# A change to a kernel

A Trainium2 kernel in raw Bass. Each change is traced through the code before it is run; then its result is given, and at the end why.

## The inputs

From the reference program:

~~~python
kernel_name = 'mk_vit_tower_cls_d1_tok_img768_r4_6041c1'
~~~

The reference program's inputs, by name, type and shape:

~~~text
x: float32 [32, 3, 112, 112]
cls_tok: float32 [1, 1, 192]
L0_tok_pl_w: float32 [192, 3, 16, 16]
L0_tok_pl_b: float32 [192]
L0_tok_pl_dw: float32 [192, 1, 3, 3]
L0_tok_pl_pw: float32 [192, 192, 1, 1]
L0_tok_pl_pwb: float32 [192]
L0_tok_pg_w1: float32 [192, 768, 1, 1]
L0_tok_pg_b1: float32 [192]
L0_tok_pg_dw: float32 [192, 1, 3, 3]
L0_tok_pg_pw: float32 [192, 192, 1, 1]
L0_tok_pg_pwb: float32 [192]
L0_tok_pg_w2: float32 [192, 192, 1, 1]
L0_tok_pg_b2: float32 [192]
L0_tok_alpha: float32 [1, 192, 1, 1]
L0_tok_f1_dw: float32 [192, 1, 3, 3]
L0_tok_f1_pw: float32 [192, 192, 1, 1]
L0_tok_f1_pwb: float32 [192]
L0_tok_f2_dw: float32 [192, 1, 3, 3]
L0_tok_f2_pw: float32 [192, 192, 1, 1]
L0_tok_f2_pwb: float32 [192]
L0_tok_f3_dw: float32 [192, 1, 3, 3]
L0_tok_f3_pw: float32 [192, 192, 1, 1]
L0_tok_f3_pwb: float32 [192]
L0_tok_ln_g: float32 [192]
L0_tok_ln_b: float32 [192]
L0_tok_cls: float32 [1, 1, 192]
L0_attn_w_qkv: float32 [192, 576]
L0_attn_w_out: float32 [192, 192]
L0_ffn_moe0_W1: float32 [192, 768]
L0_ffn_moe0_b1: float32 [768]
L0_ffn_moe0_W2: float32 [768, 192]
L0_ffn_moe0_b2: float32 [192]
L0_ffn_A1_W: float32 [5, 192, 768]
L0_ffn_A1_b: float32 [5, 768]
L0_ffn_A2_W: float32 [5, 768, 192]
L0_ffn_A2_b: float32 [5, 192]
L0_ffn_G_W: float32 [6, 192, 2]
L0_ffn_mids: int32 [64]
~~~

## The kernel

This version passes the check below. Parts that the changes do not touch are left out, as marked.

~~~python
from contextlib import ExitStack
import numpy as np
import concourse.bass as bass
from concourse import mybir
from concourse.alu_op_type import AluOpType as ALU
F32 = mybir.dt.float32
ACT = mybir.ActivationFunctionType
AXX = mybir.AxisListType.X
B, CIN, IMG, PATCH, D = 32, 3, 112, 16, 192
G = IMG // PATCH
NTOK = G * G
S = NTOK + 2
# ... lines 13 to 15 left out
DA, DB = 128, D - 128
NCH, CI = 4, 8
CT = NTOK * CI
NPAIR = NCH // 2
HD = D // 2
NH, DH = 12, 16
HP = NH // 2
NG, GI = 8, 4
NT = B // 2
ROWS = 64
NMAIN = S - 6
# ... lines 27 to 42 left out
LAYERS = ("loc", "g", "w2", "f1", "f2", "f3")
LW = 2 * D + 128
def vit_tower(nc, x, plw, w1k, had, pww, vec, bcw, cst, wqk, wout, mw1, mw2, a1, a2, gw, out_main, out_cls, h2x):
    ctx = ExitStack()
    with ctx:
        def sb(name, cols, parts=128):
            return ctx.enter_context(nc.sbuf_tensor(name, [parts, cols], F32))
        def sem(name):
            return ctx.enter_context(nc.semaphore(name))
        xreg = sb("xreg", NCH * KC * CT)
        wereg = sb("wereg", 2 * GI * HP * S)
        hadreg = sb("hadreg", CIN * 2 * D + 2 * PIX)
        gelreg = sb("gelreg", 2 * NCH * CT)
        dwreg = sb("dwreg", 2 * NCH * CT)
        mixreg = sb("mixreg", 2 * NCH * CT)
        locreg = sb("locreg", 12 * CT)
        g2reg = sb("g2reg", 6 * CT)
        cureg = sb("cureg", 6 * CT)
        tapreg = sb("tapreg", 6 * CT)
# ... lines 62 to 66 left out
        PW = sb("PW", len(LAYERS) * LW)
# ... lines 68 to 72 left out
        WE = wereg[:, 0:KC * 2 * D].rearrange("p (k n) -> p k n", k=KC)
# ... lines 74 to 76 left out
        DWA = dwreg[:, :].rearrange("p (b c n) -> p b c n", b=2, c=NCH)
        GM = mixreg[:, 0:NCH * CT].rearrange("p (c n) -> p c n", c=NCH)
        DWM = mixreg[:, NCH * CT:2 * NCH * CT].rearrange("p (c n) -> p c n", c=NCH)
        def six(reg, i=0):
            return reg[:, i * 6 * CT:(i + 1) * 6 * CT].rearrange("p (u n) -> p u n", u=6)
# ... lines 82 to 96 left out
        HE = [g2reg[:, i * HC * 2 * HD:(i + 1) * HC * 2 * HD].rearrange("p (c r n) -> p c r n", c=HC, r=2)
              for i in range(2)]
        low = locreg[:, 6 * CT:12 * CT]
        HIDT = low[:, 0:HC * GI * ROWS].rearrange("p (c i j) -> p c i j", c=HC, i=GI)
        KV = low[:, HC * GI * ROWS:HC * GI * ROWS + GI * 2 * HP * 17].rearrange("p (i h d) -> p i h d", i=GI, d=17)
# ... lines 102 to 128 left out
        PSUM = ctx.enter_context(nc.psum_tensor("PSUM", [128, 8, 512], F32))
# ... lines 130 to 133 left out
        acc_done = sem("acc_done")
        acc_read = sem("acc_read")
        centre = sem("centre")
        tap = sem("tap")
        fused = sem("fused")
        tanh_done, gate_step = sem("tanh_done"), sem("gate_step")
        d3_zero, d3_ready, t3_ready = sem("d3_zero"), sem("d3_ready"), sem("t3_ready")
# ... lines 141 to 155 left out
        pt_done, pt_lo, pt_hi, av_done, rden, o_ready = (
            sem("pt_done"), sem("pt_lo"), sem("pt_hi"), sem("av_done"), sem("rden"), sem("o_ready"))
        ot_done, ot_ready, proj_done, h2_ready, h2b_ready = (
            sem("ot_done"), sem("ot_ready"), sem("proj_done"), sem("h2_ready"), sem("h2b_ready"))
        t2_done, x2_ready, tok_ready = sem("t2_done"), sem("x2_ready"), sem("tok_ready")
        f1_done, gelu_done, f2_done, y_ready, y_free = (
            sem("f1_done"), sem("gelu_done"), sem("f2_done"), sem("y_ready"), sem("y_free"))
        h2x_stored, hc_loaded, gate_done, gate_max, gate_exp, gate_dve = (
            sem("h2x_stored"), sem("hc_loaded"), sem("gate_done"), sem("gate_max"), sem("gate_exp"), sem("gate_dve"))
# ... lines 165 to 172 stand in the diff
        for st in STEPS:
            first_unit[st] = _n
            _n += UNITS[st[0]]
        NUNITS = _n
        LAST = first_unit[STEPS[-1]]
        LAST_BANKS = (6, 7, 6, 7)
        DW = [("dw", 0), ("dw", 1), ("dw", 2), ("dw", 3), ("f1", 0), ("f1", 1), ("f2", 0), ("f2", 1), ("f3", 0), ("f3", 1)]
        dw_at = {b: i for i, b in enumerate(DW)}
        def on_pe(b):
            return ("p" + b[0][1:], b[1]) in STEPS
        def batch_units(b):
            kind, i = b
            if kind == "dw":
                return [(GA[:, 0, i, :], DWA[:, 0, i, :], "dw_loc"), (GA[:, 1, i, :], DWA[:, 1, i, :], "dw_g"),
                        (GM[:, i, :], DWM[:, i, :], "dw_mixed")]
            units = (2 * i, 2 * i + 1) if on_pe(b) else (2 * i, 2 * i + 1, 4 + i)
            return [(CUR[:, u, :], TAP[:, u, :], kind + ("_P" if u >= 4 else "_A")) for u in units]
        def centres_done(b):
            return sum(len(batch_units(c)) for c in DW[:dw_at[b] + 1])
        def taps_done(b):
            return 8 * centres_done(b)
# ... lines 194 to 199 left out
        nfused = {("w2", 0): 3, ("w2", 1): 6, ("f2", 0): 9, ("f2", 1): 12}
        def units_of_pair(i):
            return (2 * i, 2 * i + 1, 4 + i)
        def bank_of(n):
            return n % 8 if n < LAST else LAST_BANKS[n - LAST]
        def bank(n, cols, parts=slice(0, 128)):
            return PSUM[parts, bank_of(n), 0:cols]
        def times(g, k, c=0):
            return k * g + c
        def wait(eng, s, value):
            if not isinstance(value, int) or value > 0:
                eng.wait_ge(s, value)
        @block.sync
        def _(sp):
            sp.dma_start(HAD, had).then_inc(ld_had, 16)
            sp.dma_start(W1K, w1k).then_inc(ld_had, 16)
            sp.dma_start(WE[:, :, 0:DA], plw[:, :, 0:DA]).then_inc(ld_plw, 16)
            sp.dma_start(WE[:, :, 2 * DA:2 * DA + DB], plw[:, :, DA:D]).then_inc(ld_plw, 16)
# ... lines 218 to 230 left out
            sp.wait_ge(acc_done, first_unit[("p3", NPAIR - 1)] + 1)
# ... lines 232 to 251 left out
        def _(pe):
            def mm(out, lhsT, rhs, start, stop):
                return nc.tensor.matmul(out, lhsT, rhs, start=start, stop=stop)
            def free_bank(n):
                if 8 <= n < LAST:
                    pe.wait_ge(acc_read, n - 7)
                elif n >= LAST + 2:
                    pe.wait_ge(acc_read, n - 1)
            def haar_weights():
                pe.wait_ge(ld_had, 32)
                for j, (m, c0, nco) in enumerate(((0, 0, 2), (0, 2, 1), (1, 0, 2), (1, 2, 1))):
                    for h in range(2):
                        last = mm(bank(j, nco * D), HAD[:, h, m * 128:(m + 1) * 128],
                                  W1K[:, h, c0:c0 + nco, :], h == 0, h == 1)
                    last.then_inc(acc_done, 1)
            def embed(c):
                n = first_unit[("e", c)]
# ... lines 269 to 271 left out
                for j, w0 in enumerate((0, DA, 2 * DA)):
                    if c == 0 and j == 1:
                        pe.wait_ge(acc_read, 4)
                    free_bank(n + j)
                    for k in range(KC):
                        last = mm(bank(n + j, CT), WE[:, k, w0:w0 + 128], X[:, c, k, :], k == 0, k == KC - 1)
                    last.then_inc(acc_done, 1)
            def pointwise(layer, i):
                w = LAYERS.index(layer) * LW
                wa, wb, wd = PW[:, w:w + D], PW[:, w + D:w + 2 * D], PW[:, w + 2 * D:w + 2 * D + 128]
                n = first_unit[(layer, i)]
                if layer in ("loc", "g"):
                    pe.wait_ge(tap, taps_done(("dw", 2 * i + 1)))
                    b = ("loc", "g").index(layer)
                    half = slice(DB * b, DB * b + DB)
                    a_in = [DWA[:, b, 2 * i + j, :] for j in range(2)]
                    b_in = [(half, DWM[half, 2 * i + j, :]) for j in range(2)]
                else:
                    if layer == "w2":
                        pe.wait_ge(acc_read, first_unit[("g", i)] + 3)
# ... lines 292 to 319 stand in the diff
                free_bank(n)
                pe.wait_ge(dg_ready, layer)
                if layer == 2:
                    pe.wait_ge(acc_read, first_unit[("f1", i)] + 3)
                else:
                    pe.wait_ge(fused, nfused[("w2" if layer == 1 else "f2", i)])
                src, acc = CUR[:, 4 + i, :], bank(n, CT)
                mm(acc, DG[:, layer - 1, 4, :], src, True, False)
                for j, (dy, dx) in enumerate(SHIFTS):
                    last = mm(shifted(acc, dy, dx, False), DG[:, layer - 1, (dy + 1) * 3 + dx + 1, :],
                              shifted(src, dy, dx, True), False, j == len(SHIFTS) - 1)
                last.then_inc(acc_done, 1)
            def f3_tiles(i, q):
                w = LAYERS.index("f3") * LW
                wa, wb = PW[:, w:w + D], PW[:, w + D:w + 2 * D]
                n = first_unit[("f3", i)]
                free_bank(n + q)
                pe.wait_ge(d3_ready, 2 * i + q // 2 + 1)
                pe.wait_ge(acc_read, first_unit[("p3", i)] + 1)
                for u in range(2):
                    t = 8 * i + 2 * q + u
                    half = slice(DB * (q // 2), DB * (q // 2) + DB)
                    at = (8 * i + 2 * (t % 4)) * ROWS
                    out = PSUM[:, bank_of(n + q), u * D:(u + 1) * D]
                    mm(out, D3A[:, 2 * t * ROWS:(2 * t + 2) * ROWS], wa, True, False)
                    last = mm(out, D3P[half, at:at + 2 * ROWS], wb[half, :], False, True)
                last.then_inc(acc_done, 1)
            def step(kind, i):
                if kind == "w":
                    haar_weights()
                elif kind == "e":
                    embed(i)
                elif kind == "f3":
                    for q in range(4):
                        f3_tiles(i, q)
# ... lines 355 to 361 stand in the diff
                step(*st)
            def halves(n, cols):
                return PSUM[0:HD, n, 0:2 * cols].rearrange("p (k n) -> p k n", k=2)
            def transpose_in(src, n):
                out = halves(n, 2 * 128)
                for u in range(2):
                    for k in range(2):
                        last = nc.tensor.transpose(out[:, k, u * 128:(u + 1) * 128],
                                                   src[:, u * D + k * HD:u * D + (k + 1) * HD], IDN)
# ... lines 371 to 379 left out
            def q_or_k(g, which):
# ... lines 381 to 384 left out
                for m in range(2):
                    for k in range(2):
                        last = mm(out[:, m, :], WQK[:, (k * 4 + which * 2 + m) * HD:(k * 4 + which * 2 + m + 1) * HD],
                                  XT[:, k * GI * S:(k + 1) * GI * S], k == 0, k == 1)
                last.then_inc((q_done, k_done)[which], 1)
            def kt(g):
# ... lines 391 to 393 left out
                for n in range(2):
                    for i in range(2):
                        for k in range(2):
                            last = nc.tensor.transpose(PSUM[:, 4 + n, i * D + k * HD:i * D + (k + 1) * HD],
                                                       KT2[:, k * GI + 2 * n + i, :, :], IDN[0:HD, 0:HD])
                    last.then_inc(kt_done, 1)
            def scores(g, u):
# ... lines 401 to 403 left out
                for k in range(2):
                    for e in range(2):
                        last = mm(PSUM[ROWS * e:ROWS * e + ROWS, 2 + k, 0:HP * S], QT[:, k, 2 * u + e, :],
                                  BD[:, k, 2 * u + e, :, :], True, True)
                last.then_inc(s_done, 1)
            def transpose_probs(g, u):
# ... lines 410 to 415 left out
                for a in range(HP):
                    last = nc.tensor.transpose(PSUM[:, 4 + a // 3, (a % 3) * 128:(a % 3 + 1) * 128],
                                               P[:, u, 2 * a:2 * a + 2, :], IDN)
                last.then_inc(pt_done, 1)
            def attend(g, u, ahead):
                wait(pe, pt_lo, times(g, 2, u + 1))
                wait(pe, pt_hi, times(g, 2, u + 1))
                if u == 0 and ahead:
                    wait(pe, q_ready, times(g, 1, 2))
                elif u == 0:
# ... lines 426 to 428 left out
                for a in range(HP):
                    for e in range(2):
                        last = mm(PSUM[ROWS * e:ROWS * e + ROWS, 0, a * 34:(a + 1) * 34],
                                  PT[:, a, ROWS * e:ROWS * e + ROWS], KV[:, 2 * u + e, 2 * a:2 * a + 2, :], True, True)
                last.then_inc(av_done, 1)
            def transpose_out(g, u, ahead):
                wait(pe, o_ready, times(g, 2, u + 1))
                if u == 0 and ahead:
                    wait(pe, k_ready, times(g, 1, 2))
                n = 1 - u
                for k in range(2):
                    last = nc.tensor.transpose(PSUM[0:HD, n, k * 128:(k + 1) * 128], OTOK[:, k * HD:(k + 1) * HD], IDN)
                last.then_inc(ot_done, 1)
            def project(g, u):
# ... lines 443 to 445 left out
                for k in range(2):
                    last = mm(PSUM[:, 1, 0:D], OT[:, k * 128:(k + 1) * 128], WOUT[:, k * D:(k + 1) * D], k == 0, k == 1)
                last.then_inc(proj_done, 1)
            def ffn_up(g, j):
# ... lines 450 to 452 left out
                elif j == 1:
# ... lines 454 to 457 left out
                for c in (2 * j, 2 * j + 1):
                    for k in range(2):
                        last = mm(PSUM[:, 6 + j % 2, (c % 2) * GI * NMAIN:(c % 2 + 1) * GI * NMAIN],
# ... lines 461 to 463 left out
            def ffn_down(g, u):
                if u == 0:
                    wait(pe, gelu_done, times(g, 3, 3))
                for c in range(HC):
                    last = mm(PSUM[:, 7, u * D:(u + 1) * D], HIDT[:, c, 2 * u:2 * u + 2, :],
                              MW2[:, c * D:(c + 1) * D], c == 0, c == HC - 1)
                if u == 1:
                    last.then_inc(f2_done, 1)
            def body(g, ahead, ffn, down):
                scores(g, 0)
                if ahead:
# ... lines 475 to 480 stand in the diff
                    f3_tiles(NPAIR - 1, 0)
                scores(g, 1)
# ... lines 483 to 488 stand in the diff
                    f3_tiles(NPAIR - 1, 1)
                transpose_probs(g, 0)
                if ahead:
                    q_or_k(g + 1, 1)
                attend(g, 0, ahead)
                transpose_probs(g, 1)
                if ffn:
                    ffn_up(g - 1, 2)
                else:
                    f3_tiles(NPAIR - 1, 2)
                transpose_out(g, 0, ahead)
                attend(g, 1, ahead)
                if ahead:
                    kt(g + 1)
                project(g, 0)
# ... lines 504 to 511 stand in the diff
            pe.wait_ge(ld_moe, 32)
            pe.wait_ge(acc_read, LAST)
            t1(0)
            q_or_k(0, 0)
            q_or_k(0, 1)
# ... lines 517 to 523 stand in the diff
            body(NG - 1, False, True, True)
            ffn_down(NG - 2, 1)
            t2(NG - 1)
            ffn_up(NG - 1, 0)
            ffn_up(NG - 1, 1)
            ffn_up(NG - 1, 2)
            pe.wait_ge(tok_ready, NG)
            pe.wait_ge(ld_gw, 16)
            gwv = GW[:, :].rearrange("p (k r a n) -> p k r a n", k=2, r=2, a=3)
            for r in range(2):
                for a in range(3):
                    for k in range(2):
                        last = mm(PSUM[B * a:B * a + B, 0, 2 * r:2 * r + 2], TOKv[:, k, r, a, :], gwv[:, k, r, a, :],
# ... lines 537 to 540 left out
            def second_layer(r):
# ... lines 542 to 545 left out
                for c in range(HC):
                    last = mm(PSUM[0:96, 0, r * D:(r + 1) * D], HE[0][:, c, r, :], a2v[:, c, 3 + r, :], c == 0, c == HC - 1)
                if r == 1:
                    last.then_inc(e2_done, 1)
            for n, (a, c0, c1) in enumerate(((0, 0, 6), (1, 0, 6), (2, 0, 6), (3, 0, 3), (3, 3, 6), (4, 0, 3), (4, 3, 6))):
# ... lines 551 to 554 left out
                for c in range(c0, c1):
                    for k in range(2):
                        rhs = TOKv[:, k, :, a, :] if a < 3 else TOKv[:, k, a - 3, :, :]
                        last = mm(PSUM[:, nb, (c - c0) * w:(c - c0 + 1) * w],
# ... lines 559 to 562 left out
                elif n in (4, 6):
                    second_layer(n // 2 - 2)
            pe.wait_ge(e1_read, 7)
            for r in range(2):
                for c in range(HC):
                    for a in range(3):
                        last = mm(PSUM[B * a:B * a + B, 3 + r, 0:D], HE[1][:, c, r, B * a:B * a + B],
                                  a2v[:, c, a, :], c == 0, c == HC - 1)
                last.then_inc(e2_done, 1)
        @block.scalar
# ... lines 573 to 580 stand in the diff
                    read(j)
                    src = bank(j, nco * D).rearrange("p (c o) -> p c o", o=D)
                    dst = WE[:, 2 * c0 + m:2 * (c0 + nco - 1) + m + 1:2, :]
                    nc.scalar.activation(dst[:, :, DA:2 * DA], src[:, :, 0:DA], ACT.Copy)
                    nc.scalar.activation(dst[:, :, 2 * DA + DB:], src[:, :, DA:D], ACT.Copy).then_inc(acc_read, 1)
            def embed_evict(c):
                n = first_unit[("e", c)]
                for j, (dst, bias) in enumerate(((GA[:, 0, c, :], "bias_loc"), (GA[:, 1, c, :], "bias_g"),
# ... lines 589 to 596 stand in the diff
                    part = "_P" if j == 2 else "_A"
                    p = (j == 2)
                    read(n + j)
                    src = bank(n + j, CT)
                    if layer == "loc":
                        nc.scalar.activation(LOC[:, u, :], src, ACT.Identity, bias=v("plb" + part))
                        if i == 0 and j == 0:
                            act.wait_ge(gate_step, 8)
                        nc.scalar.activation(LM[:, u, :], src, ACT.Identity, bias=TH[:, 8 + p:9 + p],
                                             scale=TH[:, 4 + p:5 + p]).then_inc(acc_read, 1)
                    elif layer == "g":
                        nc.scalar.activation(G2[:, u, :], src, ACT.Gelu, bias=v("pgb" + part)).then_inc(acc_read, 1)
                    elif layer == "w2":
                        nc.scalar.activation(CUR[:, u, :], src, ACT.Copy, scale=TH[:, 2 + p:3 + p]).then_inc(acc_read, 1)
                    else:
                        nc.scalar.activation(CUR[:, u, :], src, ACT.Relu, bias=v(layer + "b" + part)).then_inc(acc_read, 1)
            def by_image(src, dst):
                s = src.rearrange("p (t i) -> p i t", i=CI)
                d = dst.rearrange("p (i r) -> p i r", r=ROWS)
                nc.scalar.activation(d[:, :, 0:NMAIN], s[:, :, 4:NTOK], ACT.Copy)
                return nc.scalar.activation(d[:, :, NMAIN:NTOK], s[:, :, 0:4], ACT.Copy)
            def d3(i):
                act.wait_ge(tap, taps_done(("f3", i)))
# ... lines 620 to 623 left out
            def depthwise_evict(layer, i):
                n = first_unit[("p%d" % layer, i)]
                read(n)
                if layer == 3:
                    act.wait_ge(d3_zero, 1)
                    by_image(bank(n, CT), D3P[:, i * CI * ROWS:(i + 1) * CI * ROWS]).then_inc(acc_read, 1)
                else:
                    nc.scalar.activation(TAP[:, 4 + i, :], bank(n, CT), ACT.Copy).then_inc(acc_read, 1)
            def f3_evict(i, q):
                n = first_unit[("f3", i)] + q
                read(n)
                nc.scalar.activation(T3[:, (4 * i + q) * 2 * D:(4 * i + q + 1) * 2 * D], bank(n, 2 * D),
                                     ACT.Copy).then_inc(acc_read, 1)
            act.wait_ge(ld_vec, 16)
            a0 = VEC["alpha_A"][0]
            nc.scalar.activation(TH[:, 0:2], V[:, a0:a0 + 2], ACT.Tanh).then_inc(tanh_done, 1)
            act.wait_ge(ld_plw, 32)
            haar_evict()
# ... lines 642 to 666 stand in the diff
                f3_evict(0, q)
            depthwise_evict(3, 1)
            def halves(n, cols):
                return PSUM[0:HD, n, 0:2 * cols].rearrange("p (k n) -> p k n", k=2)
            def xt(g):
                wait(act, t1_done, times(g, 1, 1))
                src = PSUM[0:HD, 1, :].rearrange("p (m j) -> p m j", j=ROWS)
                wait(act, k_done, times(g, 1))
                nc.scalar.activation(XT[:, :].rearrange("p (m j) -> p m j", j=S), src[:, :, 0:S], ACT.Copy).then_inc(xt_ready, 1)
            def x2t(g):
# ... lines 677 to 679 left out
                nc.scalar.activation(X2T[:, :], PSUM[0:HD, 0, :], ACT.Copy).then_inc(x2_ready, 1)
            def qt(g):
                wait(act, q_done, times(g, 1, 1))
                wait(act, s_done, times(g, 2))
                nc.scalar.activation(QT[:, :, :, 0:S].rearrange("p k i j -> p (k i) j"),
                                     PSUM[0:HD, 0, 0:2 * GI * S].rearrange("p (m j) -> p m j", j=S), ACT.Copy).then_inc(q_ready, 1)
            def kt2(g):
# ... lines 687 to 689 left out
                src = PSUM[0:HD, 1, 0:2 * GI * S].rearrange("p (m o j) -> p m o j", o=1, j=S)
                nc.scalar.activation(KT2[:, :, :, 0:S], src.to_broadcast([HD, 2 * GI, 2, S]), ACT.Copy).then_inc(k_ready, 1)
            def kv(g):
                for n in range(2):
                    wait(act, kt_done, times(g, 2, n + 1))
                    wait(act, av_done, times(g, 2))
                    for r in range(2):
                        half = slice(ROWS * r, ROWS * r + ROWS)
                        for i in range(2):
                            src = PSUM[half, 4 + n, i * D:(i + 1) * D].rearrange("p (a d) -> p a d", d=2 * DH)
                            dst = KV[half, 2 * n + i, r:NH:2, 0:DH]
                            last = nc.scalar.activation(dst, src[:, :, r * DH:(r + 1) * DH], ACT.Copy)
# ... lines 702 to 705 left out
            def probs_lo(g, u):
                wait(act, pt_done, times(g, 2, u + 1))
                wait(act, av_done, times(g, 2, u))
                nc.scalar.activation(PT[:, 0:3, :].rearrange("p a i -> p (a i)"), PSUM[:, 4, 0:384], ACT.Copy).then_inc(pt_lo, 1)
            def ot(g, u):
                wait(act, ot_done, times(g, 2, u + 1))
                wait(act, proj_done, times(g, 2, u))
                nc.scalar.activation(OT[:, :], PSUM[0:HD, 1 - u, 0:256], ACT.Copy).then_inc(ot_ready, 1)
            def gelus(g, j):
                wait(act, f1_done, times(g, 3, j + 1))
                wait(act, f2_done, times(g, 1))
                for c in (2 * j, 2 * j + 1):
                    src = PSUM[:, 6 + j % 2, (c % 2) * GI * NMAIN:(c % 2 + 1) * GI * NMAIN].rearrange("p (i j) -> p i j", j=NMAIN)
                    last = nc.scalar.activation(HIDT[:, c, :, 0:NMAIN], src, ACT.Gelu, bias=v("moe_b1", c))
# ... lines 720 to 729 stand in the diff
                    f3_evict(NPAIR - 1, 0)
                if ahead:
                    qt(g + 1)
                exps(g, 1)
                load_table(ACT.Gelu)
                if not ffn:
                    f3_evict(NPAIR - 1, 1)
                probs_lo(g, 0)
                if ffn:
                    gelus(g - 1, 0)
                if ahead:
                    kt2(g + 1)
                if ffn:
                    gelus(g - 1, 1)
                probs_lo(g, 1)
                if ffn:
                    gelus(g - 1, 2)
                else:
                    f3_evict(NPAIR - 1, 2)
                ot(g, 0)
                if ahead:
# ... lines 751 to 758 stand in the diff
            kt2(0)
# ... lines 760 to 766 stand in the diff
            x2t(NG - 1)
            for j in range(3):
                gelus(NG - 1, j)
            for n, (a, c0, c1) in enumerate(((0, 0, 6), (1, 0, 6), (2, 0, 6), (3, 0, 3), (3, 3, 6), (4, 0, 3), (4, 3, 6))):
                act.wait_ge(e1_done, n + 1)
                nb = 1 + n if n < 5 else n - 4
                w = 64 if a < 3 else 96
                for c in range(c0, c1):
                    src = PSUM[:, nb, (c - c0) * w:(c - c0 + 1) * w]
                    if a < 3:
                        src = src.rearrange("p (r n) -> p r n", r=2)
                        dst = HE[0][:, c, :, B * a:B * a + B]
                    else:
                        dst = HE[1][:, c, a - 3, :]
                    last = nc.scalar.activation(dst, src, ACT.Gelu, bias=v("exp_b1", a * HC + c))
# ... lines 782 to 787 left out
        def _(dve):
# ... lines 789 to 798 left out
            step(nc.vector.tensor_scalar(TH[:, 4:6], TH[:, 2:4], -1.0, 1.0, ALU.mult, ALU.add))
            step(nc.vector.tensor_tensor(TH[:, 6:8], TH[:, 2:4], V[:, q0:q0 + 2], ALU.mult))
            step(nc.vector.tensor_tensor(TH[:, 8:10], TH[:, 4:6], V[:, p0:p0 + 2], ALU.mult))
            step(nc.vector.tensor_tensor(TH[:, 8:10], TH[:, 8:10], TH[:, 6:8], ALU.add))
            nc.vector.memset(NIL[:, 0:1], 0.0)
            step(nc.vector.memset(NEG[:, :], -0.5))
            step(nc.vector.tensor_copy(TH[:, 0:2], TH[:, 2:4]))
            step(nc.vector.tensor_copy(TH[:, 6:8], TH[:, 4:6]))
# ... lines 807 to 818 stand in the diff
                                                       scalar=v(f, (dy + 1) * 3 + dx + 1), in1=acc,
                                                       op0=ALU.mult, op1=ALU.add).then_inc(tap, 1)
            def fuse(layer, i, other):
                n = first_unit[(layer, i)]
                for j, u in enumerate(units_of_pair(i)):
                    dve.wait_ge(acc_read, n + j + 1)
                    nc.vector.tensor_tensor(CUR[:, u, :], CUR[:, u, :], other[:, u, :], ALU.add).then_inc(fused, 1)
            for c in range(NCH):
                taps(("dw", c))
            for i in range(NPAIR):
                fuse("w2", i, LM)
                taps(("f1", i))
            for i in range(NPAIR):
                taps(("f2", i))
            fuse("f2", 0, LOC)
            taps(("f3", 0))
            fuse("f2", 1, LOC)
            def wait_bn(s, value):
                wait(dve, s, value)
                if not isinstance(value, int):
                    dve.sem_inc(passed, 1)
            def statistics(i, src, u):
                nc.vector.bn_stats(ST[:, (2 * i + u) * 6:(2 * i + u + 1) * 6], src).then_inc(stats[i], 1)
# ... lines 842 to 881 left out
            def tokens_d(g):
                wait(dve, rstd[1], times(g, 1, 1))
                wait(dve, t1_done, times(g, 1))
                for u in range(2):
                    nc.vector.tensor_scalar(XN[:, u * D:(u + 1) * D], H[:, bass.ds(times(g, 2 * D, u * D), D)], mean(1, u),
                                            RS[:, 2 + u:3 + u], ALU.subtract, ALU.mult).then_inc(xn_ready, 1)
            def tokens(g):
# ... lines 889 to 891 left out
                tokens_d(g)
# ... lines 893 to 901 left out
            def minus_max(g, u):
                wait(dve, s_done, times(g, 2, u + 1))
                s = PSUM[:, 2:4, 0:HP * S].rearrange("p k (h j) -> p k h j", j=S)
# ... lines 905 to 912 left out
            def probs_hi(g, u):
                wait(dve, pt_done, times(g, 2, u + 1))
                wait(dve, av_done, times(g, 2, u))
                nc.vector.tensor_copy(PT[:, 3:6, :].rearrange("p a i -> p (a i)"), PSUM[:, 5, 0:384]).then_inc(pt_hi, 1)
            def normalise(g, u):
                wait(dve, av_done, times(g, 2, u + 1))
                av = PSUM[:, 0, 0:NH * 17].rearrange("p (h d) -> p h d", d=17)
# ... lines 920 to 924 left out
            def residual(g, u):
                wait(dve, proj_done, times(g, 2, u + 1))
                at = bass.ds(times(g, 2 * D, u * D), D)
                nc.vector.tensor_tensor(H2[:, at], PSUM[:, 1, 0:D], H[:, at], ALU.add).then_inc(h2_ready, 1)
# ... lines 929 to 940 left out
            def ffn_out(g):
# ... lines 942 to 944 left out
                nc.vector.tensor_tensor(Y, PSUM[:, 7, 0:2 * D], H2B[:, bass.ds(times(g, 2 * D), 2 * D)], ALU.add).then_inc(y_ready, 1)
            def body(g, two_ahead, ahead, out):
                minus_max(g, 0)
                if two_ahead:
                    tokens_a(g + 2)
                minus_max(g, 1)
                if out:
                    ffn_out(g - 2)
                if two_ahead:
                    tokens_b(g + 2)
                probs_hi(g, 0)
                if two_ahead:
                    tokens_c(g + 2)
                normalise(g, 0)
                probs_hi(g, 1)
                if ahead:
                    block_diagonal(g + 1, 0)
                normalise(g, 1)
                if ahead:
                    block_diagonal(g + 1, 1)
                if two_ahead:
                    tokens_d(g + 2)
                residual(g, 0)
                residual(g, 1)
                norm2(g, 0)
# ... lines 970 to 982 stand in the diff
            block_diagonal(0, 0)
            block_diagonal(0, 1)
            tokens_d(1)
            body(0, True, True, False)
            body(1, True, True, False)
            dve.wait_ge(acc_read, NUNITS)
            with dve.Fori(2, NG - 2) as g:
                body(g, True, True, True)
            body(NG - 2, False, True, True)
            body(NG - 1, False, False, True)
            ffn_out(NG - 2)
            dve.wait_ge(gate_done, 1)
            lg = PSUM[0:96, 0, 0:4].rearrange("p (r n) -> p r n", r=2)
# ... lines 996 to 1020 left out
            for r in range(2):
                cols = slice(r * D, (r + 1) * D)
                nc.vector.tensor_tensor(EU[:, cols], PSUM[0:96, 0, cols], (EB3, EB4)[r][0:96, :], ALU.add).then_inc(e_mix, 1)
# ... lines 1024 to 1029 left out
            for r in range(2):
# ... lines 1031 to 1033 left out
                nc.vector.tensor_tensor(EU[:, second], PSUM[0:96, 3 + r, 0:D], EBK[0:96, :], ALU.add).then_inc(e_mix, 1)
                dve.wait_ge(e_mix, 5 + 2 * r)
                nc.vector.scalar_tensor_tensor(out=ER[:, second], in0=EU[:, second], scalar=GT[:, 37 + 2 * r:38 + 2 * r],
                                               in1=ER[:, cols], op0=ALU.mult, op1=ALU.add).then_inc(e_mix, 1)
        @block.gpsimd
        def _(gp):
            gp.wait_ge(acc_done, first_unit[("e", NCH - 1)] + 3)
            gp.wait_ge(ld_vec, 16)
            gp.wait_ge(ld_cst, 16)
            for k, f in enumerate(("f1_P", "f2_P", "f3_P")):
                w = V[:, VEC[f][0]:VEC[f][0] + 9].rearrange("p (t o) -> p t o", o=1).to_broadcast([128, 9, 128])
                gp.tensor_tensor(DG[:, k, :, :], IDN.rearrange("p (o n) -> p o n", o=1).to_broadcast([128, 9, 128]), w,
                                 ALU.mult).then_inc(dg_ready, 1)
            gp.wait_ge(acc_done, first_unit[("g", 1)] + 3)
            gp.memset(mixreg[:, 0:(B + B // 2) * ROWS], 0.0).then_inc(d3_zero, 1)
            gp.wait_ge(acc_done, first_unit[("w2", 1)] + 3)
            gp.wait_ge(fused, 6)
            gp.memset(QT[:, :, :, S:ROWS], 0.0)
            gp.memset(KT2[:, :, :, S:ROWS], 0.0)
            gp.memset(P[:, :, :, S:ROWS], 0.0)
            gp.memset(HIDT[:, :, :, NMAIN:ROWS], 0.0)
            gp.memset(KV, 0.0).then_inc(consts, 1)
            gp.wait_ge(consts, 1)
            for r in range(2):
                gp.memset(KV[ROWS * r:ROWS * r + ROWS, :, r:NH:2, DH:DH + 1], 1.0).then_inc(pads_zero, 1)
                gp.wait_ge(pads_zero, r + 1)
            def power(i, at, n):
                return gp.tensor_tensor(RS[:, at:at + n], VE[:, 2 * i + at % 2:2 * i + at % 2 + n],
                                        NEG[:, :].to_broadcast([128, n]), ALU.pow)
            def norms(g):
                wait(gp, var_eps[0], times(g, 1, 1))
                power(0, 0, 2).then_inc(rstd[0], 1)
                wait(gp, rstd[0], times(g, 1, 1))
                gp.tensor_tensor(RS[:, 6:8], RS[:, 0:2], PMASK.to_broadcast([128, 2]), ALU.mult).then_inc(rstd_masked, 1)
                wait(gp, var_eps[1], times(g, 1, 1))
                power(1, 2, 2).then_inc(rstd[1], 1)
            def norm2(g):
                for u in range(2):
                    wait(gp, var_eps[2], times(g, 2, u + 1))
                    gp.tensor_tensor(RS[:, 4 + u:5 + u], VE[:, 4 + u:5 + u], NEG[:, :], ALU.pow).then_inc(rstd[2], 1)
                at = bass.ds(times(g, 2 * D), 2 * D)
                gp.tensor_tensor(H2B[:, at].rearrange("p (u c) -> p u c", u=2), H2[:, at].rearrange("p (u c) -> p u c", u=2),
                                 MB2.rearrange("p (o c) -> p o c", o=1).to_broadcast([128, 2, D]), ALU.add).then_inc(h2b_ready, 1)
            def class_tokens(g):
                wait(gp, x2_ready, times(g, 1, 1))
                x2 = X2T[:, :].rearrange("p (k u e j) -> p k u e j", k=2, u=2, e=2)
                for k in range(2):
                    for r in range(2):
                        for e in range(2):
                            dst = TOKv[:, k, r, :, bass.ds(times(g, 2, 16 * e), 2)]
                            gp.tensor_copy(dst[:, 1:3, :], x2[:, k, :, e, NMAIN + r:NMAIN + 4:2].rearrange("p u a -> p a u"))
                            last = gp.tensor_copy(dst[:, 0, :], x2[:, k, :, e, NTOK + r])
                last.then_inc(tok_ready, 1)
            gp.wait_ge(ld_cst, 16)
            gp.wait_ge(ld_bc, 16)
            gp.wait_ge(gate_step, 6)
            norms(0)
            norms(1)
            def body(g, ffn, two_ahead):
                if ffn:
                    class_tokens(g - 1)
                if two_ahead:
                    norms(g + 2)
                norm2(g)
            body(0, False, True)
            with gp.Fori(1, NG - 2) as g:
                body(g, True, True)
            body(NG - 2, True, False)
            body(NG - 1, True, False)
# ... lines 1103 to 1114 left out
def kernel(**inputs):
# ... lines 1116 to 1125 left out
    x = x.reshape(KC, 128, NCH, CT).transpose(1, 2, 0, 3)
# ... lines 1127 to 1130 left out
    for name in ("pl_pw", "pg_pw", "pg_w2", "f1_pw", "f2_pw", "f3_pw"):
        w = t[name].reshape(D, D).T
        bd = z((128, 128), f32)
        bd[:DB, :DB] = w[DA:, DA:]
        bd[DB:, DB:] = w[DA:, DA:]
        blocks += [w[:DA], np.concatenate([w[DA:], w[DA:]]), bd]
    pww = np.concatenate(blocks, 1)
    def part_a(w):
        return w.reshape(D, -1)[:DA]
    def part_p(w):
        return np.concatenate([w.reshape(D, -1)[DA:]] * 2)
    def mixed(p, q):
        return np.concatenate([p.reshape(D, -1)[DA:], q.reshape(D, -1)[DA:]])
# ... lines 1144 to 1181 left out
    args = [nc.dram_tensor(k, w.shape, mybir.dt.from_np(w.dtype), kind="ExternalInput").ap() for k, w in arrays.items()]
    args.append(nc.dram_tensor("out_main", (128, NT * D), F32, kind="ExternalOutput").ap())
    args.append(nc.dram_tensor("out_cls", (96, 2 * D), F32, kind="ExternalOutput").ap())
    args.append(nc.dram_tensor("h2x", (NCLS, 2, NT, D), F32, kind="Internal").ap())
# ... lines 1186 to 1190 left out
~~~

## The check

Each version is built for the chip and then run in the instruction-level simulator with its race detector on. The run must end, and the outputs must be finite and agree with the reference within bounds. A version can fail by a data race, a semaphore race, a deadlock, NaN or inf, wrong values, a read of memory that it has not written, or a refusal by the build. The simulator fills memory that was never written with NaN and refuses most reads of bytes that still belong to an earlier tile.

## Change 1, to the kernel above

~~~diff
--- before.py
+++ after.py
@@ -165,8 +165,8 @@
         e1_done, e1_read, e2_done, e_mix, cls_stored = (
             sem("e1_done"), sem("e1_read"), sem("e2_done"), sem("e_mix"), sem("cls_stored"))
         block = ctx.enter_context(nc.Block())
-        STEPS = [("w", 0), ("e", 0), ("e", 1), ("e", 2), ("e", 3), ("loc", 0), ("g", 0), ("w2", 0),
-                 ("loc", 1), ("g", 1), ("w2", 1), ("f1", 0), ("p1", 1), ("f1", 1), ("p2", 0), ("f2", 0),
+        STEPS = [("w", 0), ("e", 0), ("e", 1), ("e", 2), ("e", 3), ("g", 0), ("loc", 0), ("w2", 0),
+                 ("g", 1), ("loc", 1), ("w2", 1), ("f1", 0), ("p1", 1), ("f1", 1), ("p2", 0), ("f2", 0),
                  ("p2", 1), ("f2", 1), ("p3", 0), ("f3", 0), ("p3", 1), ("f3", 1)]
         UNITS = {"w": 4, "e": 3, "loc": 3, "g": 3, "w2": 3, "f1": 3, "f2": 3, "f3": 4, "p1": 1, "p2": 1, "p3": 1}
         first_unit, _n = {}, 0
@@ -292,28 +292,27 @@
                         src = G2
                     else:
                         pe.wait_ge(tap, taps_done((layer, i)))
-                        if on_pe((layer, i)):
-                            pe.wait_ge(acc_read, first_unit[("p" + layer[1], i)] + 1)
                         src = TAP
                     a_in = [src[:, 2 * i + j, :] for j in range(2)]
                     b_in = [(slice(DB * j, DB * j + DB), src[DB * j:DB * j + DB, 4 + i, :]) for j in range(2)]
+                outs = [PSUM[DB * j:DB * j + DB, bank_of(n + 2), 0:CT] for j in range(2)]
                 for j in range(2):
                     free_bank(n + j)
+                    mm(bank(n + j, CT), wa[:, 0:DA], a_in[j], True, False)
+                free_bank(n + 2)
+                for j in range(2):
+                    mm(outs[j], wa[:, DA:D], a_in[j], True, False)
+                if layer[0] == "f" and on_pe((layer, i)):
+                    pe.wait_ge(acc_read, first_unit[("p" + layer[1], i)] + 1)
+                for j in range(2):
                     half, rhs = b_in[j]
-                    mm(bank(n + j, CT), wa[:, 0:DA], a_in[j], True, False)
                     mm(bank(n + j, CT), wb[half, 0:DA], rhs, False, True).then_inc(acc_done, 1)
-                free_bank(n + 2)
-                outs = [PSUM[DB * j:DB * j + DB, bank_of(n + 2), 0:CT] for j in range(2)]
                 if layer in ("loc", "g"):
-                    for j in range(2):
-                        mm(outs[j], wa[:, DA:D], a_in[j], True, False)
                     for j in range(2):
                         half, rhs = b_in[j]
                         last = mm(outs[j], wb[half, DA:D], rhs, False, True)
                 else:
-                    mm(bank(n + 2, CT), wd, src[:, 4 + i, :], True, False)
-                    for j in range(2):
-                        last = mm(outs[j], wa[:, DA:D], a_in[j], False, True)
+                    last = mm(bank(n + 2, CT), wd, src[:, 4 + i, :], False, True)
                 last.then_inc(acc_done, 1)
             def depthwise(layer, i):
                 n = first_unit[("p%d" % layer, i)]
@@ -355,7 +354,7 @@
                 elif kind[0] == "p":
                     depthwise(int(kind[1]), i)
                 else:
-                    if (kind, i) == ("loc", 0):
+                    if (kind, i) == ("g", 0):
                         pe.wait_ge(ld_pw, 16)
                     pointwise(kind, i)
             for st in STEPS[:-1]:
@@ -475,6 +474,8 @@
                     t1(g + 1)
                 if down:
                     ffn_down(g - 2, 1)
+                elif ffn:
+                    f3_tiles(NPAIR - 1, 3)
                 if ffn:
                     t2(g - 1)
                 else:
@@ -483,6 +484,8 @@
                 if ahead:
                     q_or_k(g + 1, 0)
                 if ffn:
+                    if not down:
+                        pe.wait_ge(acc_read, NUNITS)
                     ffn_up(g - 1, 0)
                     ffn_up(g - 1, 1)
                 else:
@@ -504,8 +507,6 @@
                 transpose_out(g, 1, ahead)
                 if ffn:
                     ffn_down(g - 1, 0)
-                else:
-                    f3_tiles(NPAIR - 1, 3)
                 project(g, 1)
             pe.wait_ge(ld_cst, 16)
             pe.wait_ge(ld_attn, 32)
@@ -517,7 +518,6 @@
             kt(0)
             pe.wait_ge(pads_zero, 2)
             body(0, True, False, False)
-            pe.wait_ge(acc_read, NUNITS)
             body(1, True, True, False)
             with pe.Fori(2, NG - 1) as g:
                 body(g, True, True, True)
@@ -573,8 +573,11 @@
         def _(act):
             def read(n, done=1):
                 act.wait_ge(acc_done, n + 1)
-            def centre_taps(b):
-                for src, dst, f in batch_units(b):
+            def centre_taps(b, ready=None, value=0):
+                units = batch_units(b)
+                for j, (src, dst, f) in enumerate(units):
+                    if ready is not None:
+                        act.wait_ge(ready, value + j + 1)
                     nc.scalar.activation(dst, src, ACT.Copy, scale=v(f, 4)).then_inc(centre, 1)
             def haar_evict():
                 for j, (m, c0, nco) in enumerate(((0, 0, 2), (0, 2, 1), (1, 0, 2), (1, 2, 1))):
@@ -589,8 +592,7 @@
                                                  (GM[:, c, :], "bias_mixed"))):
                     read(n + j)
                     nc.scalar.activation(dst, bank(n + j, CT), ACT.Gelu, bias=v(bias)).then_inc(acc_read, 1)
-                act.wait_ge(acc_read, n + 3)
-                centre_taps(("dw", c))
+                centre_taps(("dw", c), acc_read, n)
             def pointwise_evict(layer, i):
                 n = first_unit[(layer, i)]
                 for j, u in enumerate(units_of_pair(i)):
@@ -642,25 +644,21 @@
             for c in range(NCH):
                 embed_evict(c)
             for i in range(NPAIR):
+                pointwise_evict("g", i)
                 pointwise_evict("loc", i)
-                pointwise_evict("g", i)
                 pointwise_evict("w2", i)
-                act.wait_ge(fused, nfused[("w2", i)])
-                centre_taps(("f1", i))
+                centre_taps(("f1", i), fused, nfused[("w2", i)] - 3)
             for i in range(NPAIR):
                 if on_pe(("f1", i)):
                     depthwise_evict(1, i)
                 pointwise_evict("f1", i)
-                act.wait_ge(acc_read, first_unit[("f1", i)] + 3)
-                centre_taps(("f2", i))
+                centre_taps(("f2", i), acc_read, first_unit[("f1", i)])
             depthwise_evict(2, 0)
             pointwise_evict("f2", 0)
+            centre_taps(("f3", 0), fused, nfused[("f2", 0)] - 3)
             depthwise_evict(2, 1)
-            act.wait_ge(fused, nfused[("f2", 0)])
-            centre_taps(("f3", 0))
             pointwise_evict("f2", 1)
-            act.wait_ge(fused, nfused[("f2", 1)])
-            centre_taps(("f3", 1))
+            centre_taps(("f3", 1), fused, nfused[("f2", 1)] - 3)
             depthwise_evict(3, 0)
             d3(0)
             for q in range(4):
@@ -720,10 +718,12 @@
                 last.then_inc(gelu_done, 1)
             def load_table(function):
                 nc.scalar.activation(NIL[:, 1:2], NIL[:, 0:1], function)
-            def body(g, ahead, ffn):
+            def body(g, ahead, ffn, down=True):
                 if ahead:
                     xt(g + 1)
                 exps(g, 0)
+                if ffn and not down:
+                    f3_evict(NPAIR - 1, 3)
                 if ffn:
                     x2t(g - 1)
                 else:
@@ -751,8 +751,6 @@
                     load_table(ACT.Exp)
                     kv(g + 1)
                 ot(g, 1)
-                if not ffn:
-                    f3_evict(NPAIR - 1, 3)
             act.wait_ge(pads_zero, 2)
             xt(0)
             qt(0)
@@ -760,7 +758,7 @@
             d3(1)
             kv(0)
             body(0, True, False)
-            body(1, True, True)
+            body(1, True, True, False)
             with act.Fori(2, NG - 1) as g:
                 body(g, True, True)
             body(NG - 1, False, True)
@@ -807,12 +805,12 @@
             def taps(b, j0=0, j1=len(SHIFTS)):
                 units = batch_units(b)
                 before = taps_done(b) - 8 * len(units)
-                if j0 == 0:
-                    dve.wait_ge(centre, centres_done(b))
                 for j in range(j0, j1):
                     dy, dx = SHIFTS[j]
                     for i, (src, dst, f) in enumerate(units):
-                        if j:
+                        if j == 0:
+                            dve.wait_ge(centre, centres_done(b) - len(units) + i + 1)
+                        else:
                             dve.wait_ge(tap, before + len(units) * (j - 1) + i + 1)
                         acc = shifted(dst, dy, dx, False)
                         nc.vector.scalar_tensor_tensor(out=acc, in0=shifted(src, dy, dx, True),
@@ -970,13 +968,17 @@
                 norm2(g, 1)
             dve.wait_ge(ld_bc, 16)
             dve.wait_ge(ld_cst, 16)
-            taps(("f3", 1))
-            dve.wait_ge(acc_read, first_unit[("f3", 0)] + 2)
+            taps(("f3", 1), 0, 3)
+            dve.wait_ge(acc_read, first_unit[("f3", 0)] + 1)
             tokens_a(0)
+            taps(("f3", 1), 3, 4)
             tokens_b(0)
             tokens_c(0)
+            taps(("f3", 1), 4, 5)
+            tokens_d(0)
+            taps(("f3", 1), 5, 8)
+            dve.wait_ge(acc_read, first_unit[("f3", 0)] + 4)
             tokens_a(1)
-            tokens_d(0)
             tokens_b(1)
             tokens_c(1)
             dve.wait_ge(pads_zero, 2)
~~~

### Trace

Step 1. The diff, hunk by hunk.
- STEPS: "g" now precedes "loc" in each pair, so `first_unit` moves.
- `pointwise` on PE: all `a_in` matmuls go first, then the wait on the depthwise eviction, then the `b_in` matmuls. PSUM banks n, n+1, n+2; TAP, DWA, DWM, G2.
- `step`: the `ld_pw` wait moves to ("g", 0).
- PE `body`: `f3_tiles(NPAIR - 1, 3)` moves from body 0 to body 1; the `NUNITS` wait moves inside body 1.
- Scalar: `centre_taps` waits per unit on `acc_read` or `fused`; evictions are reordered (g before loc, f3 centres for pair 0 before p2 of pair 1); `f3_evict(NPAIR - 1, 3)` moves to body 1.
- Vector: `taps` waits on `centre` per unit; `taps(("f3", 1))` is split around the token steps; the `acc_read` waits there become +1 and +4.

Step 2. Unit numbers. w 0, e 4, 7, 10, 13, then g0 16, loc0 19, w2_0 22, g1 25, loc1 28, w2_1 31, f1_0 34, p1_1 37, f1_1 38, p2_0 41, f2_0 42, p2_1 45, f2_1 46, p3_0 49, f3_0 50, p3_1 54, f3_1 55. NUNITS is 59 and LAST is 55. Every place that names `first_unit[("g", ...)]` or `("loc", ...)` now means another point in time. The printed ones are: PE `pointwise` with its own `n = first_unit[(layer, i)]`, PE w2 `pe.wait_ge(acc_read, first_unit[("g", i)] + 3)`, the evictions, and gpsimd `gp.wait_ge(acc_done, first_unit[("g", 1)] + 3)`.

Step 3. Does the w2 wait still suffice? w2 reads G2 only. For i = 0 it waits for acc_read 19, which is g0 units 16 to 18 evicted. LM from loc is read by `fuse`, which waits for acc_read 23 and up, past loc0. This closes on `dve.wait_ge(acc_read, n + j + 1)`.

Step 4. The gpsimd wait. The diff has no hunk in the gpsimd block, so these lines stand:
`gp.wait_ge(acc_done, first_unit[("g", 1)] + 3)`
`gp.memset(mixreg[:, 0:(B + B // 2) * ROWS], 0.0).then_inc(d3_zero, 1)`.
The memset covers columns 0 to 48*64 = 3072 on all 128 partitions. CT is 49*8 = 392, so GM takes columns 0 to 1568 and DWM takes 1568 to 3136. DWM chunk 2 is columns 2352 to 2744 and chunk 3 is 2744 to 3136, so the memset covers chunk 2 entirely and most of chunk 3.

Who reads DWM? In `pointwise`, for both loc and g: `b_in = [(half, DWM[half, 2 * i + j, :]) for j in range(2)]`. For loc, b = 0 and half is partitions 0 to 64; for g it is 64 to 128. Before the change g1 was the later of the two, at units 28 to 30, so acc_done 31 covered both readers. Now g1 is units 25 to 27, and the gpsimd wait passes at acc_done 28. loc1 is units 28 to 30, and its matmuls read DWM[0:64, 2] and DWM[0:64, 3] after that count.

Step 5. Does anything else order that memset behind loc1? Earlier in the gpsimd queue stand waits for acc_done 16, `ld_vec` and `ld_cst`, and the DG products, which take a bounded time. None names loc1. On the PE side, loc1 waits for `tap` of ("dw", 3), already met by g1, and for its free banks: acc_read 21, 22, 23. It has no wait on `d3_zero`; only `depthwise_evict(3, ...)` waits on that in the printed code. So memset and loc1 matmuls are unordered in both directions. PE matmuls complete in program order, but acc_done 28 tells nothing of matmuls issued after unit 27. This is a write against a read of the same SBUF bytes with no edge between them.

Could it also alter values? If the memset lands before the `wb[half, ...]` matmuls of loc1, the local branch loses its upper channel contribution for chunks 2 and 3. gpsimd may already be parked at that wait, so the windows meet closely.

Step 6. PE accumulation order. For w2 and f layers `mm(outs[j], ..., True, False)` starts quadrants 0-1 and 2-3 of bank n+2 separately, then `mm(bank(n + 2, CT), wd, ..., False, True)` adds over all 128 partitions. The Trainium skill's PSUM page says a start clears bits only in the quadrants written, and both halves have their bits set before the add. The sums are right. w2 would match `on_pe` through "p2", but `layer[0] == "f"` excludes it.

Step 7. Deadlock from waiting on n+2 before posting unit n? For f2_0, n = 42, free_bank(44) wants acc_read 37, which is w2 and f1_0 evicted. All those units are already posted, and the scalar queue needs nothing from unit 42. It closes.

Step 8. Scalar per-unit waits. `centre_taps(("f1", 1), fused, 3)` waits for 4 and 5; the third unit is on PE, and p1 waits for `nfused` 6 itself. `centre_taps(("f3", 0), fused, 6)` waits for 7 and 8, which vector posts after `taps(("f2", 1))`; the centres for f2_1 were posted earlier on scalar, so no cycle. TAP overwrites come after each pointwise eviction's `read(n + j)`, hence after the matmuls that read TAP.

Step 9. Vector `taps` split: ("f3", 1) has two units, and at j0 = 3 it waits `before + 4 + i + 1`, matching the increments made. The token waits of 51 and 54 are met by `f3_evict(0, q)`. The exact T3 reads of `tokens_a` stand in left-out lines and are not judged.

Step 10. Moved f3 tile. Unit 58 uses bank 7 and waits for acc_read 57. In body 1 it is evicted after `exps(1, 0)`, and `pe.wait_ge(acc_read, NUNITS)` stands before `ffn_up(0, 0)` on bank 6 and `ffn_up(0, 1)` on bank 7. PE still posts unit 58 without needing later scalar work. It closes.

Step 11. Weighing. The rest of the reorder holds where printed. The standing fault is the stale gpsimd guard: with g ahead of loc, the memset of mixreg is released by g1 while loc1 still reads DWM. The missing edge exists on every schedule, so the race detector is expected to report it first; wrong values would be only a later consequence.

Verdict before the run: it fails with a data race (chance of passing: 4 in 100).

### Result

The version failed with a data race.

~~~text
RaceCondition: Single-core race (core 0)
WRITE(mixreg) without proper synchronization with prior op READ(mixreg) which is PE instruction #118, but this WRITE is only synchronized with PE instructions through #111.
Prior Instruction I-258 :  PE Matmult out=[dt.float32@PSUM_set+3072:[[4096, 64], [1, 392]]] in=[dt.float32@mixreg_set+2352:[[3136, 64], [1, 392]], dt.float32@PW_set+320:[[3072, 64], [1, 64]]] start_tensor_calc=False stop_tensor_calc=True tile_size=(64, 64) tile_position=(0, 0) 
Current Instruction I-2679 :  PL Memset wait:S[acc_done]>=28 out=[dt.float32@mixreg_set:[[3136, 128], [1, 3072]]] mode=Const constant=0  update:S[d3_zero]++1
~~~

## Trying a fix

Steps 4 and 5 already found this fault. The Memset of `mixreg` waits for `acc_done` 28, which is g1's last unit. Matmult #118 reads `mixreg` from column 2352 on 64 partitions, chunk 2 of loc1, and the Memset is synchronized only through PE #111. The guard must count loc1: 31.

~~~diff
--- before.py
+++ after.py
@@ -1047,5 +1047,5 @@
                 gp.tensor_tensor(DG[:, k, :, :], IDN.rearrange("p (o n) -> p o n", o=1).to_broadcast([128, 9, 128]), w,
                                  ALU.mult).then_inc(dg_ready, 1)
-            gp.wait_ge(acc_done, first_unit[("g", 1)] + 3)
+            gp.wait_ge(acc_done, first_unit[("loc", 1)] + 3)
             gp.memset(mixreg[:, 0:(B + B // 2) * ROWS], 0.0).then_inc(d3_zero, 1)
             gp.wait_ge(acc_done, first_unit[("w2", 1)] + 3)
~~~

`first_unit[("loc", 1)] + 3` is 31, and PE posts it after every loc1 read of DWM; g1 precedes it. No loc1 matmul waits for `d3_zero`, so the later memset closes no cycle. The printed w2 guard still rightly names g. The remaining risk is a second fault in left-out lines: a load guarded by an old unit name, or storage shared by the token steps and the split taps. The printed counts otherwise close. Chance of passing: 84 in 100.

The patched version passed the check.

The run confirms that the new wait removes the reported race and that no second fault follows in the simulator; the patched version was not run on a chip. The patch cures the fault and gives up no part of the change: only the memset's start moves behind loc1, where it stood before.

## Why change 1 failed

A guard computed from a layer's position must order the overwrite after every reader of the buffer; where the readers complete in order, a wait on the last one, or on anything ordered after it, is enough. Before the change loc1 came first, and PE matmuls complete in program order, so a wait on g1 covered both layers. The Trainium skill's overview page gives the rule: engines run in parallel, and unsynced access to the same memory is a real hazard. A chip is exposed too: zeros can reach DWM before loc1 reads it. Whether they do in a given run was not tried.

The trace in hindsight. Step 4 decided it, by tracing the stale Pool guard and matching the memset's columns against DWM chunks 2 and 3. Step 5 then showed that nothing else orders the two. Recounted: NUNITS 59, LAST 55, loc1's bank waits 21 to 23, f3 token waits 51 and 54, and unit 58 on bank 7 all hold. The pass of the patched version, with this wait alone changed, settles for the simulator the doubts about accumulation order, deadlock, per-unit waits and the moved tile in steps 6 to 10. Step 9 left the T3 reads of `tokens_a` unjudged because those lines are left out; the pass settles them there as well.

To carry over. When a step list is reordered and waits are computed from an entry's position, recompute every such wait on every engine, including blocks the diff does not touch, and check that it still covers every access to the buffer that it guards against.
